# A change to a kernel

A Trainium2 kernel in raw Bass. Each change is traced through the code before it is run; then its result is given, and at the end why.

## The inputs

The reference program's inputs, by name, type and shape:

~~~text
L0_attn_x: float32 [2, 1024, 128]
L0_attn_Wq: float32 [128, 128]
L0_attn_bq: float32 [128]
L0_attn_Wk: float32 [128, 128]
L0_attn_bk: float32 [128]
L0_attn_Wv: float32 [128, 128]
L0_attn_bv: float32 [128]
L0_attn_Wa: float32 [16, 128]
L0_attn_ba: float32 [16]
L0_attn_Wb: float32 [16, 128]
L0_attn_bb: float32 [16]
L0_attn_conv_q: float32 [128, 1, 4]
L0_attn_conv_k: float32 [128, 1, 4]
L0_attn_conv_v: float32 [128, 1, 4]
L0_attn_Wo: float32 [128, 128]
L0_attn_bo: float32 [128]
L0_ffn_w_gate: float32 [352, 128]
L0_ffn_w_up: float32 [352, 128]
L0_ffn_w_down: float32 [128, 352]
L1_attn_Wqkv: float32 [128, 384]
L1_attn_bqkv: float32 [384]
L1_attn_Wproj: float32 [128, 128]
L1_attn_bproj: float32 [128]
L1_ffn_gate_w: float32 [128, 8]
L1_ffn_sh_gate: float32 [128, 256]
L1_ffn_sh_up: float32 [128, 256]
L1_ffn_sh_down: float32 [256, 128]
L1_ffn_rt_gate: float32 [8, 128, 256]
L1_ffn_rt_up: float32 [8, 128, 256]
L1_ffn_rt_down: float32 [8, 256, 128]
~~~

## The kernel

This version passes the check below. Parts that the changes do not touch are left out, as marked.

~~~python
import concourse.bass as bass
from concourse import mybir
from contextlib import ExitStack
F32 = mybir.dt.float32
BF16 = mybir.dt.bfloat16
I32 = mybir.dt.int32
ALU = mybir.AluOpType
ACT = mybir.ActivationFunctionType
AX = mybir.AxisListType
BATCH, SEQ, D = 2, 1024, 128
TOKENS = BATCH * SEQ
P = 128
TILES = TOKENS // P
BANK = 512
# ... lines 15 to 22 left out
SLOTS = TILES + EXPERTS
WIDE_ROW = D + 4
def wait(eng, sem, value):
    if not isinstance(value, int) or value > 0:
        eng.wait_ge(sem, value)
class Chain:
    def __init__(self, eng, sem):
        self.eng, self.sem, self.n = eng, sem, 0
# ... lines 31 to 34 left out
    def link(self, instruction):
        self.mark(instruction)
        self.eng.wait_ge(self.sem, self.n)
# ... lines 38 to 53 left out
    def sb(self, name, shape, dt=F32, ctx=None):
        return (ctx or self.ctx).enter_context(self.nc.sbuf_tensor(name, shape, dt))
    def ps(self, name, shape, dt=F32, ctx=None):
# ... lines 57 to 72 left out
class Norm:
# ... lines 74 to 85 left out
    def on_vector_stats(self, ch):
# ... lines 87 to 92 left out
        nc.vector.scalar_tensor_tensor(tmp[:, 4, :], tmp[:, 3, :], D / 4, tmp[:, 2, :], ALU.mult, ALU.add).then_inc(self.s_var, 1)
    def on_scalar(self, act):
        act.preload_act_table(ACT.Sqrt)
        act.wait_ge(self.s_var, 1)
        self.nc.scalar.activation(self.std[:, :], self.tmp[:, 4, :], ACT.Sqrt, bias=self.k.eps[:, 0:1], scale=1.0 / D).then_inc(self.s_std, 1)
# ... lines 98 to 100 left out
    def on_vector_apply(self, dve, at=0, count=TILES):
        dve.wait_ge(self.s_rstd, 1)
        for t in range(at, at + count):
            self.nc.vector.tensor_scalar(self.xn[:, t, :], self.k.x[:, t, :], self.mean[:, t:t + 1],
                                         self.rstd[:, t:t + 1], ALU.subtract, ALU.mult).then_inc(self.s_xn, 1)
class Quant:
# ... lines 107 to 119 left out
    def on_vector(self, ch, src, slot, s_y):
# ... lines 121 to 127 left out
        nc.vector.scalar_tensor_tensor(self.y[:, slot, :], xs, ONE_BELOW, magic, ALU.mult, ALU.add).then_inc(s_y, 1)
# ... lines 129 to 133 left out
class Prepare:
# ... lines 135 to 190 left out
    def on_scalar(self, act):
# ... lines 192 to 196 left out
        nc.scalar.copy(k.down_wT[0:KT[2][1], 2, :], self.turned[2][0:KT[2][1], 2 * D:3 * D]).then_inc(self.s_ready, 1)
def fp4_ffn(k, tag, a, rows_drams=None, moe=None, delta=None):
    nc = k.nc
    PAIRS = TILES // 2
# ... lines 201 to 203 left out
    with ExitStack() as ctx:
# ... lines 205 to 222 left out
        with nc.Block() as block:
# ... lines 224 to 232 left out
            def _(dve):
                chx, chh = Chain(dve, s_xdve), Chain(dve, s_hdve)
                def quantise_x(g):
                    wait(dve, ln.s_xn, (g + 1) * XTILES)
                    wait(dve, s_xq, g - 1)
                    qx.on_vector(chx, ln.xn[:, g * XTILES:(g + 1) * XTILES, :].rearrange("p t c -> p (t c)"), g % 2, s_xy)
                def quantise_h(j):
# ... lines 240 to 242 left out
                    wait(dve, s_hq, j - 1)
                    qh.on_vector(chh, h[:, :, :].rearrange("p s c -> p (s c)"), j % 2, s_hy)
                def residual(j):
                    dve.wait_ge(s_yd, j + 1)
                    xs = k.x[:, 2 * j:2 * j + 2, :].rearrange("p t c -> p (t c)")
                    nc.vector.scalar_tensor_tensor(xs, y[:, j % 2, 0:2 * D], 0.5, xs, ALU.mult, ALU.add).then_inc(s_res, 1)
# ... lines 249 to 275 left out
            def _(pool):
                def finish_x(g):
# ... lines 278 to 280 left out
                    wait(pool, s_xtp, g - 1)
                    qx.on_gpsimd_scale(xq[:, g % 2, :], g % 2).then_inc(s_xq, 1)
                def finish_h(j):
# ... lines 284 to 286 left out
                    wait(pool, s_tp, j)
# ... lines 288 to 299 left out
            def _(pe):
                def turn_x(g, evicted):
                    pe.wait_ge(s_xq, g + 1)
                    wait(pe, s_hqT, evicted)
                    wait(pe, s_xqT, g - 1)
# ... lines 305 to 307 left out
                def gate_up(j):
                    pe.wait_ge(s_xqT, j // 2 + 1)
                    wait(pe, s_h, j)
# ... lines 311 to 315 left out
                def turn_h(j):
                    pe.wait_ge(s_hq, j + 1)
                    pe.wait_ge(s_xqT, XG if j > 1 else XG - 1)
                    wait(pe, s_hqT, j)
# ... lines 320 to 323 left out
                def project(j):
                    pe.wait_ge(s_hqT, j + 1)
                    wait(pe, s_res, j - 1)
# ... lines 327 to 350 left out
            def _(act):
                def columns(g):
                    act.wait_ge(s_xtp, g + 1)
                    nc.scalar.copy(xqT[:, g * XTILES * P:(g + 1) * XTILES * P], tp[:, g % 2, :]).then_inc(s_xqT, 1)
                def gate(j):
                    act.wait_ge(s_gu, j + 1)
                    wait(act, s_h, j)
                    nc.scalar.activation(silu[:, :, :], gu[:, :, 0, 0:FF], ACT.Silu).then_inc(s_silu, 1)
                def hidden_columns(j):
                    act.wait_ge(s_tp, j + 1)
                    wait(act, s_yd, j)
                    nc.scalar.copy(hqT[:, :, 0:2, :].rearrange("p s t c -> p s (t c)"), tp[:, :, 0:2 * P])
                    nc.scalar.copy(hqT[0:KT[2][1], :, 2, :], tp[0:KT[2][1], :, 2 * P:3 * P]).then_inc(s_hqT, 1)
# ... lines 364 to 378 left out
HEADS = 16
DH = D // HEADS
TAPS = 4
CHUNK = 32
CHUNKS = SEQ // CHUNK
NC = BATCH * CHUNKS
PAIRS = CHUNK // 2
NORM_EPS = 1e-6
class Delta:
# ... lines 388 to 396 left out
        self.bias = k.sb("d_bias", [P, 5], ctx=ctx)
# ... lines 398 to 404 left out
    def on_sync(self, sp, w):
        for m, name in enumerate("qkv"):
            sp.dma_start(self.wT[:, m, :], w[f"w{name}T"]).then_inc(self.s_w, 16)
            sp.dma_start(self.bias[:, m:m + 1], w[f"b{name}"]).then_inc(self.s_w, 16)
            sp.dma_start(self.taps[:, m, :], w[f"conv_{name}"]).then_inc(self.s_w, 16)
        for m, name in enumerate("ab"):
            sp.dma_start(self.gT[:, m, :], w[f"w{name}T"]).then_inc(self.s_w, 16)
            sp.dma_start(self.bias[:, 3 + m:4 + m], w[f"b{name}"]).then_inc(self.s_w, 16)
        sp.dma_start(self.woT[:, :], w["woT"]).then_inc(self.s_w, 16)
        sp.dma_start(self.bo[:, :], w["bo"].to_broadcast([P, P])).then_inc(self.s_w, 16)
    def on_gpsimd(self, pool):
# ... lines 416 to 421 left out
        nc.gpsimd.affine_select(out=heads(self.same_head), in_=heads(self.same_head), compare_op=ALU.is_ge, fill=0.0, base=0,
                                pattern=[[-DH, HEADS], [0, DH]], channel_multiplier=1).then_inc(self.s_mask, 1)
        pool.wait_ge(self.s_mask, 3)
        nc.gpsimd.affine_select(out=heads(self.same_head), in_=heads(self.same_head), compare_op=ALU.is_ge, fill=0.0,
                                base=DH - 1, pattern=[[DH, HEADS], [0, DH]], channel_multiplier=-1).then_inc(self.s_mask, 1)
    def on_vector(self, dve):
# ... lines 428 to 430 left out
        nc.vector.tensor_reduce(self.channel[:, :], k.ident[:, :].rearrange("p (h e) -> p e h", e=DH), AX.X,
                                ALU.add).then_inc(self.s_maskv, 1)
# ... lines 433 to 437 left out
def delta_attention(k, delta):
    with ExitStack() as ctx:
# ... lines 440 to 445 left out
        with ExitStack() as inner:
# ... lines 447 to 451 left out
            first = k.sb("first", [P, PAIRS, DH, NC], ctx=inner)
# ... lines 453 to 458 left out
def delta_front(k, delta, qT, kT, decay, nab, bv):
# ... lines 460 to 462 left out
    NB = TOKENS // BANK
# ... lines 464 to 466 left out
    Q, K, V = 0, 1, 2
# ... lines 468 to 473 left out
    with ExitStack() as ctx:
# ... lines 475 to 495 left out
        with nc.Block() as block:
            @block.gpsimd
            def _(pool):
                nc.gpsimd.memset(pad[:, :, :, 0:LEAD], 0.0)
                nc.gpsimd.memset(pad[:, :, :, LEAD + SEQ:PAD], 0.0).then_inc(s_pad, 1)
# ... lines 501 to 506 left out
                for m in range(2):
                    nc.gpsimd.tensor_copy(gwide[:, m, :].rearrange("p (h d) -> p h d", d=DH),
                                          delta.gT[:, m, :].unsqueeze(2).to_broadcast([P, HEADS, DH])).then_inc(s_g, 1)
            @block.tensor
            def _(pe):
                def turn(g):
                    wait(pe, s_xT, g - 1)
# ... lines 514 to 517 left out
                def project(n):
                    m, c = PROJECTED[n]
                    wait(pe, s_xT, c + 1)
                    wait(pe, s_used, n - 3)
# ... lines 522 to 529 left out
                def value_conv(c):
                    b, o = c // PER_SEQ, c % PER_SEQ * BANK
                    pe.wait_ge(s_used, 2 * NB + PER_SEQ * (b + 1))
                    wait(pe, s_value, c - 1)
# ... lines 534 to 544 left out
                def key_factors(c):
                    pe.wait_ge(s_inv, 1)
                    wait(pe, s_fin, c - 1)
# ... lines 548 to 572 left out
            def _(act):
                def columns(g):
                    act.wait_ge(s_tp, g + 1)
                    nc.scalar.copy(xnT[:, g * BANK:(g + 1) * BANK], tp[:, g % 2, :]).then_inc(s_xT, 1)
                def projected(n):
# ... lines 578 to 580 left out
                    nc.scalar.activation(pad[:, m, b, LEAD + o:LEAD + o + BANK], ps[:, n % 4, :], ACT.Silu,
                                         bias=delta.bias[:, m:m + 1]).then_inc(s_used, 1)
# ... lines 583 to 595 left out
                def query(b):
                    act.wait_ge(s_cvq, b + 1)
                    to = qT[:, :, b * CHUNKS:(b + 1) * CHUNKS].rearrange("p t n -> p n t")
                    nc.scalar.activation(to, by_chunk(conv[:, Q, b, :]), ACT.Silu)
                def gate(n, to, bias):
                    act.wait_ge(s_pj, n + 1)
                    nc.scalar.activation(to, by_chunk(ps[:, n % 4, :]), ACT.Sigmoid, bias=bias).then_inc(s_used, 1)
# ... lines 603 to 631 left out
            def _(dve):
                ch = Chain(dve, s_dve)
                def tap(m, b, j):
                    dst, at = (conv_last[:, :], SEQ - BANK) if m == V else (conv[:, m, b, :], 0)
                    src, by = pad[:, m, b, at + j:SEQ + j], delta.taps[:, m, j:j + 1]
# ... lines 637 to 675 left out
def delta_scan(k, delta, hist, qT, kT, decay, nab, bv, qa, s1):
# ... lines 677 to 680 left out
    with ExitStack() as ctx:
# ... lines 682 to 711 left out
        with nc.Block() as block:
            @block.gpsimd
            def _(pool):
# ... lines 715 to 717 left out
                def decays(kind, p):
                    wait(pool, s_state[kind], p)
                    pool.wait_ge(s_aa, p + 1)
                    nc.gpsimd.tensor_tensor(decayed[:, kind], before(kind, p), spread(aa[:, p, :]), ALU.mult).then_inc(s_dec[kind], 1)
                def add_first(kind, p):
                    pool.wait_ge(s_dec[kind], p + 1)
                    pool.wait_ge(s_o1[kind], p + 1)
                    nc.gpsimd.tensor_tensor(decayed[:, kind], decayed[:, kind], outer1[:, kind], ALU.add).then_inc(s_added[kind], 1)
                nc.gpsimd.memset(start[:, OWN], 0.0).then_inc(s_init, 1)
                nc.gpsimd.tensor_copy(start[:, THROUGH], delta.channel[:, :].unsqueeze(2).to_broadcast([P, DH, NC])).then_inc(s_init, 1)
                def join_own(p):
                    pool.wait_ge(s_added[OWN], p + 1)
                    pool.wait_ge(s_o2[OWN], p + 1)
                    nc.gpsimd.tensor_tensor(hist[:, OWN, p], decayed[:, OWN], outer2_own[:, :, :], ALU.add).then_inc(s_state[OWN], 1)
# ... lines 732 to 745 left out
            def _(act):
                nc.scalar.copy(ga[:, :, 1, :], by_pair(decay[:, :, :])[:, :, 1, :]).then_inc(s_ga, 1)
                for p in range(PAIRS):
                    for kind in (THROUGH, OWN):
                        act.wait_ge(s_w[kind], p + 1)
                        nc.scalar.copy(s1[:, kind, p, :], sums[:, kind, 0, 0, :]).then_inc(s_kept[kind], 1)
# ... lines 752 to 759 left out
            def _(pe):
# ... lines 761 to 766 left out
                def add_rows(kind, p):
                    pe.wait_ge(s_prod[kind], p + 1)
                    wait(pe, s_kept[kind], p)
# ... lines 770 to 795 left out
            def _(dve):
                def product(kind, p):
                    dve.wait_ge(s_key, p + 1)
                    wait(dve, s_state[kind], p)
# ... lines 800 to 802 left out
                def weights(kind, p):
# ... lines 804 to 808 left out
                    if kind == OWN:
                        u = sums[:, kind, 2]
                        nc.vector.tensor_tensor(u, sums[:, kind, 1], bv[:, two, :], ALU.add).then_inc(s_ub, 1)
# ... lines 812 to 815 left out
                    nc.vector.tensor_tensor(wt[:, kind, 2, :], u[:, 1, :], wt[:, kind, 0, :], ALU.add).then_inc(s_w[kind], 1)
                def outers(kind, p):
# ... lines 818 to 821 left out
                    wait(dve, s_state[kind], p)
                    nc.vector.tensor_tensor(halves(second), halves(spread(wt[:, kind, 2, :])), key(p, 1),
                                            ALU.mult).then_inc(s_o2[kind], 1)
                def join_through(p):
                    dve.wait_ge(s_o2[THROUGH], p + 1)
                    dve.wait_ge(s_added[THROUGH], p + 1)
                    nc.vector.tensor_tensor(hist[:, THROUGH, p], decayed[:, THROUGH], outer2[:, THROUGH], ALU.add).then_inc(s_state[THROUGH], 1)
# ... lines 829 to 850 left out
                nc.vector.tensor_scalar(delta.q_norm[:, 1, :], delta.q_norm[:, 0, :], NORM_EPS, None, ALU.add).then_inc(s_qn, 1)
                dve.wait_ge(s_qn, 1)
                nc.vector.reciprocal(delta.q_scale[:, :], delta.q_norm[:, 1, :])
def delta_starts(k, delta, hist, first, qT, qa, nab, bv, decay, s1, qw, z, zT, za, zw):
# ... lines 855 to 858 left out
    with ExitStack() as ctx:
# ... lines 860 to 871 left out
        with nc.Block() as block:
            @block.gpsimd
            def _(pool):
                def first_weights(piece, step):
# ... lines 876 to 882 left out
                    elif step == 2:
                        pool.wait_ge(s_piece, 2 * piece + 1)
                        nc.gpsimd.tensor_tensor(own, own, of_first(bv[:, :, :]), ALU.add).then_inc(s_piece, 1)
# ... lines 886 to 895 left out
                nc.gpsimd.memset(first[:, 0], 0.0).then_inc(s_piece, 1)
# ... lines 897 to 929 left out
            def _(dve):
                def weigh_own(n):
                    p, second = n // 2, n % 2 or n == 2 * LAST
                    state = hist[:, 0, p]
                    to, by = (state, qT[:, 2 * p + 1, :]) if second else (first[:, p + 1], qa[:, p + 1, :])
# ... lines 935 to 947 left out
            def _(act):
                def transition(c):
                    if c >= 4:
                        act.wait_ge(s_chain, BATCH * (c - 3))
                    nc.scalar.copy(*spread(1, c)).then_inc(s_fin[1], 1)
                transition(0)
                transition(1)
                for c in range(CHUNKS):
# ... lines 956 to 960 left out
                    nc.scalar.copy(S[:, c % 2], psS[:, c % 2, 0:BATCH]).then_inc(s_S, 1)
                    if c - CHUNKS // 2 - 3 in EARLY_Z:
                        act.wait_ge(s_z, CHUNKS // 2)
                        nc.scalar.copy(*z_group(z, zT, c - CHUNKS // 2 - 3)).then_inc(s_early, 1)
def z_group(z, zT, c):
    at = slice(c * BANK // CHUNK, (c + 1) * BANK // CHUNK)
    return (zT[:, :, at].rearrange("p t n -> p n t"), z[:, c * BANK:(c + 1) * BANK].rearrange("p (n t) -> p n t", t=CHUNK))
def z_scaled(pool, k, zT, za, zw, decay, w1, c):
    at = slice(c * BANK // CHUNK, (c + 1) * BANK // CHUNK)
    first = lambda ap: ap[:, :, :].rearrange("p (q t) n -> p q t n", t=2)[:, :, 0, at]
# ... lines 971 to 974 left out
def delta_out(k, delta, hist, first, z, kT, decay, w1, qw, zT, za, zw, oT, spare):
    nc = k.nc
    NB = TOKENS // BANK
# ... lines 978 to 983 left out
    with ExitStack() as ctx:
# ... lines 985 to 994 left out
        with nc.Block() as block:
# ... lines 996 to 1002 left out
            def _(pe):
# ... lines 1004 to 1011 left out
                def dots(c):
                    to = z[:, c * BANK:c * BANK + BANK // 2]
                    nc.tensor.matmul(to, delta.same_head[:, :], qw[:, :, columns(c)], start=True, stop=False)
                    nc.tensor.matmul(to, delta.same_head[:, :], zw[:, :, columns(c)], start=False, stop=True).then_inc(s_dots, 1)
# ... lines 1016 to 1042 left out
            def _(dve):
                for n, c in enumerate(ORDER):
# ... lines 1045 to 1048 left out
                    if n >= 2:
                        wait(dve, s_o, n - 1)
# ... lines 1051 to 1053 left out
                    if n >= 1:
                        nc.vector.tensor_tensor(first[:, 1:, :, at], first[:, 1:, :, at], through[:, n % 2], ALU.add)
                        dve.wait_ge(s_weighed, n + 1)
                        nc.vector.tensor_tensor(hist[:, 0, :, :, at], hist[:, 0, :, :, at], late, ALU.add).then_inc(s_ready, 1)
# ... lines 1058 to 1061 left out
                    nc.vector.tensor_tensor(extra[:, n % 2, 0], extra[:, n % 2, 0], za[:, 0, at], ALU.add).then_inc(s_extra, 1)
# ... lines 1063 to 1071 left out
            def _(act):
                for c in LATE_Z:
                    nc.scalar.copy(*z_group(z, zT, c)).then_inc(s_z, 1)
                for n, c in enumerate(ORDER):
                    act.wait_ge(s_o, n + 1)
                    to = oT[:, c * BANK:(c + 1) * BANK].rearrange("p (n q t) -> p t q n", t=2, q=PAIRS)
# ... lines 1078 to 1120 left out
def moe_ffn(k, moe, rows_dram, result_dram, tag, out=None):
    with ExitStack() as ctx:
        which = k.sb(f"which{tag}", [P, SLOTS], I32, ctx=ctx)
        rows = k.sb(f"rows{tag}", [P, SLOTS, WIDE_ROW], ctx=ctx)
# ... lines 1125 to 1131 left out
def moe_front(k, moe, which, rows, rows_dram, s_rows, tag):
    nc = k.nc
    NB = TOKENS // BANK
    GROUP = BANK // P
    ET = [P, EXPERTS, TILES]
    with ExitStack() as ctx:
# ... lines 1138 to 1142 left out
        top, score, first, spot = (f(n, [P, TILES]) for n in ("top", "score", "first", "spot"))
# ... lines 1144 to 1162 left out
        with nc.Block() as block:
# ... lines 1164 to 1178 left out
            def _(pe):
# ... lines 1180 to 1190 left out
                def count():
# ... lines 1192 to 1232 left out
            def _(act):
                ln.on_scalar(act)
                act.preload_act_table(ACT.Sigmoid)
                for g in range(NB):
                    act.wait_ge(s_tp, g + 1)
                    nc.scalar.copy(xnT[:, g * BANK:(g + 1) * BANK], gu[:, g // 2, g % 2, :]).then_inc(s_xT, 1)
# ... lines 1239 to 1246 left out
            def _(dve):
# ... lines 1248 to 1253 left out
                def residual(c):
                    dve.wait_ge(s_y, c + 1)
                    xr = k.x[:, GROUP * c:GROUP * (c + 1), :].rearrange("p t c -> p (t c)")
                    nc.vector.scalar_tensor_tensor(xr, y[:, c % 2, :], 0.5, xr, ALU.mult, ALU.add).then_inc(s_res, 1)
# ... lines 1258 to 1306 left out
def moe_routed(k, moe, which, rows, result_dram, s_rows, tag, out):
    nc = k.nc
    with ExitStack() as ctx:
# ... lines 1310 to 1320 left out
        s_added, s_tx, s_xT, s_gu, s_silu, s_h, s_th, s_hT, s_y, s_res, s_stored, s_out = (k.sem(f"{n}{tag}") for n in names)
        s_back = [k.sem(f"s_back{n}{tag}") for n in range(4)]
        with nc.Block() as block:
            @block.sync
            def _(sp):
# ... lines 1326 to 1329 left out
                if out is not None:
                    for g in range(4):
                        sp.wait_ge(s_added, g + 1)
                        sp.dma_start(out.rearrange("b (t p) c -> p (b t) c", p=P)[:, 4 * g:4 * g + 4, :], k.x[:, 4 * g:4 * g + 4, :]
                                     ).then_inc(s_out, 16)
                    sp.wait_ge(s_out, 4 * 16)
            @block.tensor
            def _(pe):
                def to_columns(j):
# ... lines 1339 to 1341 left out
                    nc.tensor.transpose(tpx[:, j % 2, 0:P], rows[:, j, 0:D], k.ident[:, :]).then_inc(s_tx, 1)
# ... lines 1343 to 1381 left out
            def _(act):
                def columns(j):
# ... lines 1384 to 1386 left out
                    nc.scalar.copy(rowsT[:, j % 2, :], tpx[:, j % 2, 0:P]).then_inc(s_xT, 1)
                def hidden_columns(j):
# ... lines 1389 to 1391 left out
                    nc.scalar.copy(hT[:, j % 2, :], tph[:, j % 2, 0:INNER]).then_inc(s_hT, 1)
# ... lines 1393 to 1403 left out
            def _(dve):
# ... lines 1405 to 1416 left out
                for g in range(4):
                    dve.wait_ge(s_back[g], 16)
                    xr = k.x[:, 4 * g:4 * g + 4, :].rearrange("p t c -> p (t c)")
                    nc.vector.scalar_tensor_tensor(xr, back[:, 4 * g:4 * g + 4, :].rearrange("p t c -> p (t c)"), 0.5, xr,
                                                   ALU.mult, ALU.add).then_inc(s_added, 1)
# ... lines 1422 to 1425 left out
            def _(pool):
                for n in range(ROW_LOADS):
                    pool.wait_ge(s_rows[n], 16)
                for j in range(SLOTS):
                    pool.wait_ge(s_res, j + 1)
                    nc.gpsimd.indirect_dma_start(out=result_dram[:, :],
                                                 out_offset=bass.IndirectOffsetOnAxis(ap=rows[:, j, D:D + 1].bitcast(I32), axis=0),
# ... lines 1433 to 1439 stand in the diff
SCALE = float(DH) ** -0.5
MASKED = -1e30
BIG = 3e38
HALFQ = QT // 2
PLACE = [i if i < HALFQ else QT + HALFQ - 1 - i for i in range(QT)]
def queries_of(j, par):
    spots = sorted(PLACE[i] // 2 for i in range(j, QT) if PLACE[i] % 2 == par)
# ... lines 1447 to 1457 left out
MASKS = [[k for k, (j, par) in enumerate(item) if PLACE[j] % 2 == par] for item in ITEMS]
# ... lines 1459 to 1461 left out
GROUPS = ((0, 1), (1, 2), (2, 4), (4, 8), (8, 12), (12, 16))
EARLY = 3
def pieces_of(u):
    at, out = 0, []
# ... lines 1466 to 1496 left out
def causal_attention(k, w, parts_dram, tag="_c"):
    nc = k.nc
    NB = TOKENS // BANK
    NQK = 2 * NB
    RING = 4
    ring = ring_table()
    with ExitStack() as ctx:
        QA = k.sb("QA", [P, HEADS, SEQ], BF16, ctx=ctx)
        KA = k.sb("KA", [P, HEADS, SEQ], BF16, ctx=ctx)
        V = k.sb("V", [P, BATCH, QT, HEADS, DH + 1], ctx=ctx)
        wqkv = k.sb("c_wqkv", [P, 3 * D], ctx=ctx)
        wp = k.sb("c_wp", [P, D], ctx=ctx)
        bias = k.sb("c_bias", [P, 2], ctx=ctx)
# ... lines 1510 to 1516 left out
        rest = k.sb("qk_rest", [P, RING, BANK], ctx=ctx)
        parts = k.sb("qk_parts", [P, RING, PARTS, BANK], BF16, ctx=ctx)
# ... lines 1519 to 1524 left out
        ones = k.sb("c_ones", [PARTS, SEQ], BF16, ctx=ctx)
# ... lines 1526 to 1529 left out
        YT = k.sb("YT", [P, BATCH, SEQ], ctx=ctx)
        den = k.sb("c_den", [P, 2 * P], ctx=ctx)
        rec = k.sb("c_rec", [P, 2 * P], ctx=ctx)
        bank = k.ps("c_bank", [P, 8, BANK], ctx=ctx)
        ln = Norm(k, tag, ctx)
        O, tm = bank[:, 6, :], bank[:, 7, :].bitcast(BF16)
        (s_w, s_ldve, s_t, s_xT, s_qk, s_hi, s_rest, s_mid, s_lo, s_v, s_vcopy, s_set, s_fill, s_bias, s_ones, s_fresh) = (
            k.sem(n) for n in ("s_cw", "s_cldve", "s_ct", "s_cxT", "s_qk", "s_hi", "s_rest", "s_mid", "s_lo", "s_v",
                               "s_vcopy", "s_cset", "s_cfill", "s_cbias", "s_cones", "s_cfresh"))
        s_out = [k.sem(f"s_parts{r}") for r in range(RING)]
        s_gat = [k.sem(f"s_gather{g}") for g in range(len(GROUPS))]
        (s_mx, s_nm, s_neg, s_split, s_ms, s_tm, s_tme, s_row, s_st, s_pt, s_mk, s_av, s_ot, s_den, s_rec, s_bc, s_yn,
         s_y) = (
            k.sem(n) for n in ("s_mx", "s_nm", "s_neg", "s_split", "s_ms", "s_tm", "s_tme", "s_row", "s_st", "s_pt",
                               "s_mk", "s_av", "s_ot", "s_den", "s_crec", "s_bc", "s_yn", "s_cy"))
        s_yt = [k.sem("s_yt0"), k.sem("s_yt1")]
        s_sum = k.sem("s_csum")
        NOUT = 8
        def slot_of(x):
            return bank[:, 2 * ring[x][0]:2 * ring[x][0] + 2, :]
        def free_slot(eng, x):
# ... lines 1551 to 1556 stand in the diff
                sp.dma_start(wqkv[:, :], w["wqkv"]).then_inc(s_w, 16)
                for m in range(2):
                    sp.dma_start(bias[:, m:m + 1], w["bqkv"][m * D:(m + 1) * D].rearrange("(p a) -> p a", a=1)).then_inc(s_w, 16)
                sp.dma_start(wide[:, 0, :], w["bqkv"][2 * D:].rearrange("(a n) -> a n", a=1).to_broadcast([P, D])).then_inc(s_w, 16)
                sp.dma_start(wide[:, 1, :], w["bproj"].rearrange("(a n) -> a n", a=1).to_broadcast([P, D])).then_inc(s_w, 16)
                sp.dma_start(wp[:, :], w["wproj"]).then_inc(s_w, 16)
                sp.wait_ge(s_ones, 1)
                for b in range(BATCH):
                    o = HALFP * b + MAXROW
                    sp.dma_start(KA[o:o + PARTS, :, :], ones[:, :].unsqueeze(1).to_broadcast([PARTS, HEADS, SEQ])).then_inc(s_fill, 16)
# ... lines 1567 to 1587 stand in the diff
                        o = HALFP * b + MAXROW
                        sp.dma_start(QA[o:o + PARTS, h, :], nrows[b * PARTS * QT:(b + 1) * PARTS * QT, :]).then_inc(s_row, 16)
                def send_out(h):
                    sp.wait_ge(s_ot, h + 1)
                    for par in range(2):
                        for b in range(BATCH):
                            g = 2 * par + b
                            dst = YT[h * DH:(h + 1) * DH, b, :].rearrange("p (n two c) -> p two n c", two=2, c=P)[:, par]
                            sp.dma_start(dst, OT[32 * g:32 * g + DH, h % 2, :].rearrange("p (n c) -> p n c", c=P)).then_inc(s_yt[h % 2], 16)
                            sp.dma_start(den[h * DH + 2 * g:h * DH + 2 * g + 2, :], OT[32 * g + DH:32 * g + DH + 1, h % 2, :]
                                         ).then_inc(s_yt[h % 2], 16)
                rows = outs = 0
                for u in range(-1, HEADS * NST + 1):
# ... lines 1601 to 1607 stand in the diff
                        outs += 1
            @block.gpsimd
            def _(pool):
                nc.gpsimd.memset(ones[:, :], 1.0).then_inc(s_ones, 1)
                nc.gpsimd.memset(zeros[:, :], 0.0).then_inc(s_set, 1)
                nc.gpsimd.memset(zb[:, :], 0.0).then_inc(s_set, 1)
                nc.gpsimd.memset(fresh[:, :, :], -BIG).then_inc(s_fresh, 1)
                pool.wait_ge(s_fresh, 1)
                for p in range(HALFQ):
                    first = (2 * HALFQ + 1) * p
                    nc.gpsimd.memset(fresh[:, :, first], BIG).then_inc(s_fresh, 1)
                    nc.gpsimd.memset(fresh[:, :, first + p + 1], BIG).then_inc(s_fresh, 1)
                nc.gpsimd.memset(V[:, :, :, :, DH:DH + 1].rearrange("p b j h a -> p (b j h a)"), 1.0).then_inc(s_set, 1)
                nc.gpsimd.tensor_copy(sel[:, :, :, :], k.ident[:, :].rearrange("p (h s) -> p s h", s=DH).unsqueeze(3).to_broadcast(
                    [P, DH, HEADS, DH])).then_inc(s_set, 1)
                pool.wait_ge(s_set, 4)
                for n, base in enumerate((0, HALFP, -HALFP)):
# ... lines 1625 to 1629 left out
                for n, t in enumerate((idm, future)):
                    for half, s, shift in ((0, 0, 0), (0, 1, 1), (1, 0, 2), (1, 1, 0)):
                        at = slice(HALFP * half, HALFP * (half + 1))
                        nc.gpsimd.tensor_copy(t[at, s, :], shifted[at, 3 * n + shift, :]).then_inc(s_set, 1)
                def add_bias():
                    pool.wait_ge(s_w, 6 * 16)
                    pool.wait_ge(ln.s_xn, TILES)
                    nc.gpsimd.tensor_tensor(k.x[:, :, :], k.x[:, :, :], wide[:, 1, :].unsqueeze(1).to_broadcast([P, TILES, D]),
                                            ALU.add).then_inc(s_bias, 1)
                def split(h):
                    pool.wait_ge(s_neg, h + 1)
                    wait(pool, s_tm, h - 1)
# ... lines 1642 to 1647 left out
                    nc.gpsimd.tensor_tensor(q[:, :, 0, :], nm, z, ALU.add).then_inc(s_split, 1)
                    pool.wait_ge(s_split, 4 * h + 2)
                    nc.gpsimd.tensor_tensor(lf, nm, q[:, :, 0, :], ALU.subtract).then_inc(s_split, 1)
                    pool.wait_ge(s_split, 4 * h + 3)
                    nc.gpsimd.tensor_tensor(q[:, :, 1, :], lf, z, ALU.add).then_inc(s_split, 1)
                    pool.wait_ge(s_split, 4 * h + 4)
                    nc.gpsimd.tensor_tensor(q[:, :, 2, :], lf, q[:, :, 1, :], ALU.subtract).then_inc(s_ms, 1)
                def causal(u):
                    _, pieces = pieces_of(u)
                    starts = [pieces[m][3] + P * (PLACE[pieces[m][0]] // 2 - pieces[m][2]) for m in MASKS[u % NST]]
                    if starts:
                        pool.wait_ge(s_pt, u + 1)
                        for n, at in enumerate(starts):
# ... lines 1661 to 1664 left out
                rows = 0
                for u in range(-1, HEADS * NST):
                    while rows < (HEADS if u >= ENDED else maxima_due(u) // NMX):
                        split(rows)
                        if rows == 0:
                            add_bias()
                        rows += 1
                    if u >= 0:
                        causal(u)
            @block.vector
            def _(dve):
                ln.on_vector_stats(Chain(dve, s_ldve))
                ln.on_vector_rstd(dve)
# ... lines 1678 to 1684 stand in the diff
                    dve.wait_ge(s_hi, n + 1)
# ... lines 1686 to 1692 stand in the diff
                dve.wait_ge(s_set, 3)
                for g in range(4):
                    dve.wait_ge(s_v, g + 1)
                    b, j0 = g * 4 // QT, g * 4 % QT
                    nc.vector.tensor_tensor(V[:, b, j0:j0 + 4, :, 0:DH], bank[:, g, :].rearrange("p (j h d) -> p j h d", j=4, d=DH),
                                            wide[:, 0, :].rearrange("p (h d) -> p h d", d=DH).unsqueeze(1).to_broadcast([P, 4, HEADS, DH]),
                                            ALU.add).then_inc(s_vcopy, 1)
                dve.wait_ge(s_fresh, 1 + 2 * HALFQ)
                for m in range(HEADS * NMX):
                    h, n = m // NMX, m % NMX
                    if n == 0:
                        wait(dve, s_neg, h - 1)
# ... lines 1705 to 1707 left out
                    if n == NMX - 1:
                        dve.wait_ge(s_nm, m + 1)
                        wait(dve, s_ms, h - 1)
                        nc.vector.tensor_tensor_scan(runmax[:, h % 2].rearrange("p b n -> p (b n)"), fresh[:, :, :].rearrange("p b n -> p (b n)"),
                                                     blockmax[:, h % 2].rearrange("p b n -> p (b n)"), 0.0, ALU.max, ALU.min).then_inc(s_neg, 1)
                for r in range(2):
                    dve.wait_ge(s_yt[r], 16 * NOUT * HEADS // 2)
                nc.vector.reciprocal(rec[:, :], den[:, :]).then_inc(s_rec, 1)
                for b in range(BATCH):
                    for par in range(2):
# ... lines 1718 to 1720 left out
                        nc.vector.tensor_tensor(y, y, bank[:, g, :].rearrange("p (n c) -> p n c", c=P), ALU.mult).then_inc(s_yn, 1)
                dve.wait_ge(s_bias, 1)
                for g in range(4):
                    dve.wait_ge(s_y, g + 1)
                    xr = k.x[:, 4 * g:4 * g + 4, :].rearrange("p t c -> p (t c)")
                    nc.vector.tensor_tensor(xr, xr, bank[:, 4 + g, :], ALU.add).then_inc(s_sum, 1)
                    dve.wait_ge(s_sum, g + 1)
                    k.tile_stats(4 * g, 4)
            @block.scalar
            def _(act):
                def columns(c):
                    act.wait_ge(s_t, c + 1)
# ... lines 1733 to 1739 stand in the diff
                for n in range(NQK):
                    m, r = n % 2, n % RING
# ... lines 1742 to 1753 stand in the diff
                    nc.scalar.copy(nrows[:, :], tm[0:BATCH * PARTS * QT, 0:P]).then_inc(s_tme, 1)
                def copy_out(h):
                    act.wait_ge(s_av, (h + 1) * len(VALUES))
                    wait(act, s_yt[h % 2], 16 * NOUT * (h // 2))
                    nc.scalar.copy(OT[:, h % 2, :], O).then_inc(s_ot, 1)
                rows = outs = 0
                for u in range(-1, HEADS * NST + 1):
                    if 0 <= u < HEADS * NST:
# ... lines 1762 to 1765 left out
                    while rows < rows_due(u):
                        rows_out(rows)
                        rows += 1
# ... lines 1769 to 1772 left out
            def _(pe):
                def turn_tiles(c):
                    for t in range(4 * c, 4 * c + 4):
                        pe.wait_ge(ln.s_xn, t + 1)
                        o = PLACE[t % QT] % HALFQ * P
                        ins = nc.tensor.transpose(bank[:, c, o:o + P], ln.xn[:, t, :], k.ident[:, :])
                    ins.then_inc(s_t, 1)
                def project(c):
                    pe.wait_ge(s_xT, c + 1)
                    for m in range(2):
                        n = 2 * c + m
                        wait(pe, s_rest, n - RING + 1)
                        nc.tensor.matmul(bank[:, 4 + n % RING, :], wqkv[:, m * D:(m + 1) * D], xnT[:, c * BANK:(c + 1) * BANK],
                                         start=True, stop=True).then_inc(s_qk, 1)
                keep_busy(k, bank[:, 7, :], 4)
# ... lines 1788 to 1793 left out
                for t in range(TILES):
                    o = (t // QT * QT + PLACE[t % QT]) * P
                    ins = nc.tensor.matmul(bank[:, t // 4, (t % 4) * D:(t % 4 + 1) * D], xnT[:, o:o + P], wqkv[:, 2 * D:],
                                           start=True, stop=True)
                    if t % 4 == 3:
                        ins.then_inc(s_v, 1)
                pe.wait_ge(s_vcopy, 4)
                pe.wait_ge(s_rest, NQK)
                pe.wait_ge(s_set, 18)
                def group_of(h):
                    return next(g for g, (h0, h1) in enumerate(GROUPS) if h0 <= h < h1)
# ... lines 1805 to 1811 stand in the diff
                    for n, end in zip(starts, starts[1:] + [HALFQ]):
                        i, spot = blocks[n]
                        for b in range(BATCH):
                            at = slice(HALFP * b, HALFP * b + MAXROW)
                            ins = nc.tensor.matmul(out[:, b, n * P:end * P], QA[at, h, PLACE[i] * P:(PLACE[i] + 1) * P],
                                                   KA[at, h, spot * P:(spot + end - n) * P], start=True, stop=True, skip_group_check=True)
                    for n, (i, spot) in enumerate(blocks):
                        if spot == PLACE[i]:
                            for s in range(2):
                                for b in range(BATCH):
                                    at = slice(HALFP * b, HALFP * (b + 1))
# ... lines 1823 to 1825 left out
                def max_to_rows(h):
                    pe.wait_ge(s_ms, h + 1)
                    wait(pe, s_tme, h)
                    nc.tensor.transpose(tm[0:BATCH * PARTS * QT, 0:P], nparts[:, h % 2].rearrange("p b s i -> p (b s i)"),
                                        shifted[:, 0, :]).then_inc(s_tm, 1)
                def score_item(u):
# ... lines 1832 to 1838 left out
                    for j, par, f, o, n in pieces:
                        for b in range(BATCH):
                            at = slice(HALFP * b, HALFP * b + MAXROW + PARTS)
                            q = QA[at, h, :].rearrange("p (n two c) -> p two n c", two=2, c=P)[:, par, f:f + n // P, :]
                            ins = nc.tensor.matmul(out[:, b, o:o + n], KA[at, h, PLACE[j] * P:(PLACE[j] + 1) * P], q, start=True, stop=True)
                    ins.then_inc(s_st, 1)
                def value_group(a):
# ... lines 1846 to 1849 left out
                    if items[0] == 0:
                        wait(pe, s_ot, h)
# ... lines 1852 to 1859 left out
                for u in range(-1, HEADS * NST):
# ... lines 1861 to 1865 left out
                    while rows < rows_due(u):
                        max_to_rows(rows)
                        rows += 1
# ... lines 1869 to 1871 left out
                keep_busy(k, bank[:, 4, :], 9)
                pe.wait_ge(s_rec, 1)
                for b in range(BATCH):
                    for par in range(2):
                        g = 2 * par + b
                        for half in range(2):
                            ins = nc.tensor.matmul(bank[:, g, half * 2 * P:(half + 1) * 2 * P], sel[:, 2 * g + half].rearrange("p h d -> p (h d)"),
                                                   rec[:, :], start=True, stop=True)
                        ins.then_inc(s_bc, 1)
                pe.wait_ge(s_ot, HEADS)
                for t in range(TILES):
                    if t % QT == 0:
                        pe.wait_ge(s_yn, 2 * (t // QT + 1))
                    o = PLACE[t % QT] * P
                    ins = nc.tensor.matmul(bank[:, 4 + t // 4, (t % 4) * D:(t % 4 + 1) * D], YT[:, t // QT, o:o + P],
                                           wp[:, :], start=True, stop=True)
                    if t % 4 == 3:
                        ins.then_inc(s_y, 1)
def build_program(nc, a, out):
    with ExitStack() as ctx:
# ... lines 1892 to 1898 stand in the diff
            k.in_stage(fp4_ffn, "_f1", a, rows_drams, None, delta)
            k.in_stage(delta_attention, delta)
        moe = Moe(k, ctx)
        k.in_stage(fp4_ffn, "_f2", a, None, moe)
        k.in_stage(moe_ffn, moe, rows_drams[0], result_dram, "_m1")
        k.in_stage(causal_attention, a, parts_dram)
        k.in_stage(moe_ffn, moe, rows_drams[1], result_dram, "_m2", out)
def kernel(**inputs):
    import numpy as np
    import concourse.bacc as bacc
    from concourse.bass_utils import run_bass_kernel_spmd
    d0 = {n[len("L0_attn_"):]: np.asarray(v) for n, v in inputs.items() if n.startswith("L0_attn_")}
    arrays = {"x": d0["x"], "woT": d0["Wo"].T, "bo": d0["bo"].reshape(1, D)}
    for n in "qkv":
        arrays[f"w{n}T"] = d0[f"W{n}"].T
        arrays[f"b{n}"] = d0[f"b{n}"].reshape(D, 1)
        arrays[f"conv_{n}"] = d0[f"conv_{n}"].reshape(D, TAPS)
    for n in "ab":
        arrays[f"w{n}T"] = d0[f"W{n}"].T
# ... lines 1918 to 1925 stand in the diff
    nc = bacc.Bacc("TRN2", target_bir_lowering=False, num_devices=1)
    aps = {n: nc.dram_tensor(f"in_{n}", v.shape, mybir.dt.from_np(v.dtype), kind="ExternalInput").ap()
           for n, v in arrays.items()}
    out = nc.dram_tensor("out", (BATCH, SEQ, D), F32, kind="ExternalOutput").ap()
    build_program(nc, aps, out)
    r = run_bass_kernel_spmd(nc, [{f"in_{n}": v for n, v in arrays.items()}], core_ids=[0])
    return r.results[0]["out"]
~~~

## The check

Each version is built for the chip and then run in the instruction-level simulator with its race detector on. The run must end, and the outputs must be finite and agree with the reference within bounds. A version can fail by a data race, a semaphore race, a deadlock, NaN or inf, wrong values, a read of memory that it has not written, or a refusal by the build. The simulator fills memory that was never written with NaN and refuses most reads of bytes that still belong to an earlier tile. The race detector takes semaphore waits and drains, with what follows from them, as order. Queue order serves between TensorE's matmuls and transposes, except in the row-tile case below; on another engine it does not order a compute instruction's write after an earlier compute instruction's read, whatever the distance. It also counts as data races, when nothing orders them, two engines on one PSUM bank and 32-partition quadrant, reads included; two matmuls from different row tiles of one tiling mode into one bank and quadrant; and two Pool instructions in which different Q7 cores both read or both write the same 16 partitions, the cores being counted from each operand's start partition. A wait on an engine's compute instruction covers its earlier compute instructions. Most reads of SBUF or PSUM bytes last written under another tensor's name are refused, padding included.

## Change 1, to the kernel above

~~~diff
--- before.py
+++ after.py
@@ -1433,7 +1433,9 @@
                                                  in_=results[:, j, :], in_offset=None).then_inc(s_stored, 16)
 QT = SEQ // P
 PARTS = 3
-COPIES = (((0, 0, 3), (3, 0, 2), (5, 0, 1)), ((3, 0, 3), (0, 1, 1), (1, 0, 0)))
+SLOT = ((1, 0, 2), (0, 2, 1))
+STORED = (((0, 2), (1, 3)), ((0, 3), (0, 1)))
+GATHERED = (((0, 2), (0, 4)), ((2, 4), (0, 4)))
 PRODUCTS = 6
 MAXROW = PRODUCTS * DH
 HALFP = P // BATCH
@@ -1551,6 +1553,17 @@
             before = ring[x][1]
             if before is not None:
                 eng.wait_ge((s_pt, s_nm)[before[0]], before[1] + 1)
+        def all_stored(eng):
+            for r in range(RING):
+                eng.wait_ge(s_out[r], 16 * len(STORED[r % 2]) * NQK // RING)
+        def gather(eng, g, m):
+            h0, h1 = GROUPS[g]
+            for b in range(BATCH):
+                o, at = HALFP * b, slice(b * SEQ, (b + 1) * SEQ)
+                for first, end in GATHERED[m]:
+                    eng.dma_start((QA, KA)[m][o:o + (end - first) * DH, h0:h1, :],
+                                  parts_dram[m, first:end].rearrange("s (d h) t -> (s d) h t", h=HEADS)[:, h0:h1, at]).then_inc(s_gat[g], 16)
+                    o += (end - first) * DH
         with nc.Block() as block:
             @block.sync
             def _(sp):
@@ -1567,21 +1580,14 @@
                 for n in range(NQK):
                     c, m = n // 2, n % 2
                     sp.wait_ge(s_lo, n + 1)
-                    for s0, part, count in COPIES[m]:
-                        src = parts[:, n % RING, part:part + count, :] if count else parts[:, n % RING, part:part + 1, :].to_broadcast([P, 2, BANK])
-                        sp.dma_start(parts_dram[m, :, :, s0:s0 + (count or 2), c * BANK:(c + 1) * BANK].rearrange("h d s t -> (h d) s t"),
-                                     src).then_inc(s_out[n % RING], 16)
-                for r in range(RING):
-                    sp.wait_ge(s_out[r], 16 * len(COPIES[r % 2]) * NQK // RING)
-                def gather(g):
-                    h0, h1 = GROUPS[g]
-                    for b in range(BATCH):
-                        o, at = HALFP * b, slice(b * SEQ, (b + 1) * SEQ)
-                        for m, dst in enumerate((QA, KA)):
-                            sp.dma_start(dst[o:o + MAXROW, h0:h1, :], parts_dram[m, h0:h1, :, :, at].rearrange("h d s t -> (d s) h t")
-                                         ).then_inc(s_gat[g], 16)
+                    to = 0
+                    for first, end in STORED[m]:
+                        sp.dma_start(parts_dram[m, to:to + end - first, :, c * BANK:(c + 1) * BANK].rearrange("s p t -> p s t"),
+                                     parts[:, n % RING, first:end, :]).then_inc(s_out[n % RING], 16)
+                        to += end - first
+                all_stored(sp)
                 for g in range(EARLY):
-                    gather(g)
+                    gather(sp, g, 1)
                 def send_rows(h):
                     sp.wait_ge(s_tme, h + 1)
                     for b in range(BATCH):
@@ -1601,7 +1607,8 @@
                     while rows < rows_due(u):
                         send_rows(rows)
                         if EARLY + rows < len(GROUPS):
-                            gather(EARLY + rows)
+                            gather(sp, EARLY + rows, 0)
+                            gather(sp, EARLY + rows, 1)
                         rows += 1
                     while outs < outs_due(u):
                         send_out(outs)
@@ -1678,7 +1685,8 @@
                 ln.on_vector_apply(dve)
                 def low(n):
                     dve.wait_ge(s_mid, n + 1)
-                    nc.vector.tensor_tensor(parts[:, n % RING, 2, :], rest[:, n % RING, :], parts[:, n % RING, 1, :],
+                    hi, mid, lo = SLOT[n % 2]
+                    nc.vector.tensor_tensor(parts[:, n % RING, lo, :], rest[:, n % RING, :], parts[:, n % RING, mid, :],
                                             ALU.subtract).then_inc(s_lo, 1)
                 for n in range(NQK):
                     m = n % 2
@@ -1686,7 +1694,7 @@
                     if n >= RING:
                         dve.wait_ge(s_lo, n - RING + 1)
                     nc.vector.scalar_tensor_tensor(rest[:, n % RING, :], bank[:, 4 + n % RING, :], bias[:, m:m + 1],
-                                                   parts[:, n % RING, 0, :], ALU.add, ALU.subtract).then_inc(s_rest, 1)
+                                                   parts[:, n % RING, SLOT[m][0], :], ALU.add, ALU.subtract).then_inc(s_rest, 1)
                     if n >= 1:
                         low(n - 1)
                 low(NQK - 1)
@@ -1733,7 +1741,7 @@
                     nc.scalar.copy(xnT[:, c * BANK:(c + 1) * BANK], bank[:, c, :]).then_inc(s_xT, 1)
                 def middle(n):
                     act.wait_ge(s_rest, n + 1)
-                    nc.scalar.copy(parts[:, n % RING, 1, :], rest[:, n % RING, :]).then_inc(s_mid, 1)
+                    nc.scalar.copy(parts[:, n % RING, SLOT[n % 2][1], :], rest[:, n % RING, :]).then_inc(s_mid, 1)
                 ln.on_scalar(act)
                 act.wait_ge(s_w, 6 * 16)
                 columns(0)
@@ -1742,12 +1750,15 @@
                     if m == 0 and n // 2 + 1 < NB:
                         columns(n // 2 + 1)
                     act.wait_ge(s_qk, n + 1)
-                    wait(act, s_out[r], 16 * len(COPIES[m]) * (n // RING))
-                    nc.scalar.activation(parts[:, r, 0, :], bank[:, 4 + r, :], ACT.Identity, bias=bias[:, m:m + 1]).then_inc(s_hi, 1)
+                    wait(act, s_out[r], 16 * len(STORED[m]) * (n // RING))
+                    nc.scalar.activation(parts[:, r, SLOT[m][0], :], bank[:, 4 + r, :], ACT.Identity, bias=bias[:, m:m + 1]).then_inc(s_hi, 1)
                     if n >= 1:
                         middle(n - 1)
                 middle(NQK - 1)
                 act.preload_act_table(ACT.Exp)
+                all_stored(act)
+                for g in range(EARLY):
+                    gather(act, g, 0)
                 def rows_out(h):
                     act.wait_ge(s_tm, h + 1)
                     wait(act, s_row, 16 * BATCH * h)
@@ -1805,7 +1816,7 @@
                 def max_item(m):
                     h, blocks = m // NMX, BLOCKS[HALFQ * (m % NMX):HALFQ * (m % NMX + 1)]
                     if m % NMX == 0:
-                        pe.wait_ge(s_gat[group_of(h)], 16 * 2 * BATCH)
+                        pe.wait_ge(s_gat[group_of(h)], 16 * 2 * 2 * BATCH)
                     free_slot(pe, (1, m))
                     out = slot_of((1, m))
                     starts = [n for n in range(HALFQ) if n == 0 or blocks[n] != (blocks[n - 1][0], blocks[n - 1][1] + 1)]
@@ -1892,7 +1903,7 @@
         k = Kernel(nc, ctx)
         rows_drams = [nc.dram_tensor(f"sorted_rows{n}", (SLOTS * P, WIDE_ROW), F32, kind="Internal").ap() for n in range(2)]
         result_dram = nc.dram_tensor("routed_results", (TOKENS + SLOTS * P, D), F32, kind="Internal").ap()
-        parts_dram = nc.dram_tensor("qk_parts_dram", (2, HEADS, DH, PRODUCTS, TOKENS), BF16, kind="Internal").ap()
+        parts_dram = nc.dram_tensor("qk_parts_dram", (2, 4, D, TOKENS), BF16, kind="Internal").ap()
         k.ffn_weights(ctx)
         with ExitStack() as early:
             delta = Delta(k, early)
@@ -1918,8 +1929,12 @@
         arrays[f"b{n}"] = np.repeat(d0[f"b{n}"], DH).reshape(D, 1)
     for n in ("w_gate", "w_up", "w_down"):
         arrays[n] = inputs[f"L0_ffn_{n}"]
-    for n in ("Wqkv", "bqkv", "Wproj", "bproj"):
+    for n in ("Wproj", "bproj"):
         arrays[n.lower()] = inputs[f"L1_attn_{n}"]
+    for n in ("Wqkv", "bqkv"):
+        w = np.asarray(inputs[f"L1_attn_{n}"])
+        by_head = w[..., :2 * D].reshape(w.shape[:-1] + (2, HEADS, DH))
+        arrays[n.lower()] = np.concatenate([np.swapaxes(by_head, -1, -2).reshape(w.shape[:-1] + (2 * D,)), w[..., 2 * D:]], axis=-1)
     for n in ("gate_w", "sh_gate", "sh_up", "sh_down", "rt_gate", "rt_up", "rt_down"):
         arrays[n] = inputs[f"L1_ffn_{n}"]
     arrays = {n: np.ascontiguousarray(v) for n, v in arrays.items()}
~~~

### Trace

1. Hunks in order.
 - `COPIES` becomes `SLOT`, `STORED`, `GATHERED`. `PRODUCTS`, `MAXROW` (48) and `HALFP` (64) stay.
 - New helpers `all_stored(eng)` on `s_out[r]` and `gather(eng, g, m)`, which reads `parts_dram`, writes QA or KA and increments `s_gat[g]`.
 - sync: stores go to `parts_dram[m, slot, channel, token]`; early gathers only for m=1.
 - sync, later groups: both m.
 - vector: `low` and the `rest` operation index `parts` through SLOT.
 - scalar: `middle` and the hi activation index through SLOT, and the `s_out` wait uses STORED. After the Exp preload come `all_stored(act)` and the m=0 gathers.
 - tensor: the `s_gat` threshold doubles.
 - `parts_dram` shape becomes (2, 4, D, TOKENS).
 - host: the q and k columns of Wqkv and bqkv are permuted.

2. Do the six product rows still pair correctly? SLOT gives (hi, mid, lo) positions. For q, hi=1, mid=0, lo=2, so `parts` holds [mid, hi, lo]. For k, hi=0, mid=2, lo=1, giving [hi, lo, mid]. STORED for q copies 0:2 then 1:3, so DRAM holds [mid, hi, hi, lo]. STORED for k copies 0:3 then 0:1, giving [hi, lo, mid, hi]. GATHERED for q reads 0:2 then 0:4: mid, hi, mid, hi, hi, lo. For k it reads 2:4 then 0:4: mid, hi, hi, lo, mid, hi. The pairs are mm, hh, mh, hl, hm, lh. The old table had q = hi, mid, lo, hi, mid, hi against k = mid, hi, hi, hi, mid, lo, which is hm, mh, lh, hh, mm, hl. Both are the same set of six; only the fp32 summing order changes.

3. Does the channel order agree with the gather? The host reshapes the last axis to (2, HEADS, DH), swaps the last two and flattens, so column m*128 + d*16 + h holds head h, component d. The projection uses `wqkv[:, m * D:(m + 1) * D]` as the stationary operand, so output partition p = d*16 + h. The bias is loaded from `w["bqkv"][m * D:(m + 1) * D]`, permuted alike: for the 1-D bias `w.shape[:-1]` is empty and the result has 384 entries. Columns from 2*D on are concatenated unchanged, so V and `wide[:, 0, :]` keep their order. The gather splits `"s (d h) t -> (s d) h t"` with h=16, which matches d*16 + h. Merging s and d needs stride(s) = 8 * stride(d): 128*2048 = 262144 and 8*16*2048 = 262144. The view exists as one dimension. QA and KA both receive rows s*8 + d, so each component meets its own partner.

4. Shapes of the store. For n=0, m=0, c=0, the first pair writes `parts_dram[0, 0:2, :, 0:512]` viewed as [128, 2, 512] from `parts[:, 0, 0:2, :]`; the second writes 2:4 from slots 1:3. For n=1 they are [128, 3, 512] to 0:3 and [128, 1, 512] to 3:4. For n=7, c=3, tokens are 1536:2048 and the ring slot is 3. The last dimension is a contiguous 1 KiB run, and `parts` keeps partitions on dimension 0. No element of DRAM is named twice, and all four DRAM slots for every token are written before any gather of 0:4.

5. Shapes of the gather. For g=0, m=0, b=0, the source is [16, 1, 1024] into QA[0:16, 0:1, :], then o=16 and [32, 1, 1024] into QA[16:48]. For b=1, o starts at 64 and ends at 112. For g=5 the heads are 12:16 and rows are the same. The end at 48 equals MAXROW, so the KA ones rows (48:51 and 112:115) and the rows from `send_rows` do not overlap. There is no hole in 0:48 that a matmul would read unwritten. Descriptors are 2 KiB runs, at most 32*4 for one DMA, far from a count limit.

6. Is a slot of `parts` read before it is written? Trip n=0: scalar writes slot 1 and increments `s_hi`; vector waits `s_hi` 1 and reads `SLOT[0][0]` = 1, then writes `rest` and increments `s_rest`. `middle(0)` waits `s_rest` 1 and writes slot 0. `low(0)` waits `s_mid` 1, reads slot 0 and writes slot 2. Trip n=1: hi in 0, mid in 2, lo in 1, under the same waits. sync waits `s_lo` n+1; that increment follows mid, which follows hi, so all three slots are complete before the store.

7. Could reusing a ring slot overwrite data that a store still reads? At n=4, r=0, scalar waits `s_out[0]` for 16*2*1 = 32. Two stores of n=0 give exactly 32, and the stores for n=4 come only after `s_lo` 5, which needs this activation. So no later increment can fill the count. The Trainium skill's DMA page warns that two in-flight DMAs sharing a semaphore spoil intermediate values; here only the full sum is used. The later writes to mid and lo follow through `s_hi`, `s_rest` and `s_mid`.

8. `all_stored`: each r is used twice, so 16*2*8//4 = 64, and r%2 equals m because RING is even. Four stores raise each of `s_out[0..3]` to 64. The wait is the final value on both sync and scalar, so both engines' gathers follow all stores to DRAM, including those issued by the other queue. Issue order is not relied on here.

9. Is the shared `s_gat[g]` a semaphore race? For g below 3, sync adds 2 batches * 2 pieces * 16 = 64 for KA and scalar adds 64 for QA. For g of 3, 4, 5 sync adds both, 128. The tensor engine waits for 16*2*2*BATCH = 128, the complete total in either case. No subset satisfies it, so the arrival order of the two queues is irrelevant. `max_item` takes this wait at each head's first item, before reading QA and KA. The left-out opening of `score_item` cannot be read, but nothing printed lets a head's score run on another group.

10. Could the new wait on scalar hang? `all_stored(act)` stands after `middle(NQK - 1)`. The chain to 64 is `s_mid` 8, `low(7)`, `s_lo` 8, and sync's last stores. Vector's `low(7)` needs nothing scalar issues later. sync before its stores waits `s_ones`, which is not printed as produced by later scalar work. `all_stored(sp)` is not dependent on scalar's gathers either. Later, `rows_out(0)` waits for `s_tm`, which needs head 0 maxima and thus `s_gat[0]`; scalar issued its three QA groups before that. Group 3 arrives after `send_rows(0)`, needed only for head 4, and EARLY + rows reaches 5 at rows=2. The cycle does not close.

11. Engine legality: scalar may issue a plain DMA (HWDGE per the Trainium skill's DMA page); source and destination are both bf16, so no cast. The scalar activations before it write `parts`, not QA or KA. The preload does not touch those bytes. Names `first`, `end`, `to` are local in their functions, and `hi, mid, lo` are local in `low`. `COPIES` has no remaining printed use.

12. Weighing: pairing, permutation, slots, counts and ordering all agree. The riskiest new access is scalar's DMA into QA from bytes sync stored, closed by `eng.wait_ge(s_out[r], 16 * len(STORED[r % 2]) * NQK // RING)`, with the consumer closed by the 128 wait on `s_gat`. Left-out lines keep a small remainder of doubt. The forecast is a pass.

Verdict before the run: it passes the check (chance of passing: 90 in 100).

### Result

The version passed the check. It also gave the right result on a Trainium2 chip.

## Why change 1 passed

A near version failed with a semaphore race:

~~~text
SemaphoreRace: PE (I-8025) waits for semaphore $130 s_gather0 >= 64, which can be met by SP (I-6227) (incremented it to 16), Activation (I-7419) (incremented it to 32), SP (I-6228) (incremented it to 48), Activation (I-7420) (incremented it to 64) and also by Activation (I-7420) (incremented it to 64), SP (I-6229) (incremented it to 80), Activation (I-7421) (incremented it to 96), SP (I-6230) (incremented it to 112): on hardware the wait may pass after either.
~~~

From that version to this one:

~~~diff
--- before.py
+++ after.py
@@ -1817,5 +1817,5 @@
                     h, blocks = m // NMX, BLOCKS[HALFQ * (m % NMX):HALFQ * (m % NMX + 1)]
                     if m % NMX == 0:
-                        pe.wait_ge(s_gat[group_of(h)], 16 * 2 * BATCH)
+                        pe.wait_ge(s_gat[group_of(h)], 16 * 2 * 2 * BATCH)
                     free_slot(pe, (1, m))
                     out = slot_of((1, m))
~~~

The new layout makes eight DMAs per head group: two tensors, two batches and two pieces in `GATHERED[m]`, each adding 16 to `s_gat[g]`, 128 in all. For the first three groups they are split between two queues, `gather(sp, g, 1)` and `gather(act, g, 0)`. The easiest thing to miss was the tensor engine's threshold, which the kernel before the change kept at `16 * 2 * BATCH`, 64, right for its four DMAs per group. The line that holds is `pe.wait_ge(s_gat[group_of(h)], 16 * 2 * 2 * BATCH)`: 128 is the whole total, so no mix of arrivals short of all eight meets it.

The near version keeps 64. Its message shows `s_gather0 >= 64` met by SP I-6227 and I-6228 with Activation I-7419 and I-7420, while I-6229, I-6230 and I-7421 still raise it to 112. The wait could pass with pieces of QA or KA not yet landed. The deciding rule is the one behind the message: where the increments that the wait counts are DMAs', as here, an increment that the wait does not count must be ordered after the wait or after the increments that it counts. The Trainium skill's DMA page gives the reason on hardware: each of up to 16 engines posts its own increment, and two DMAs in flight on one semaphore can fill each other's count. The near version's effect on a chip was not run.

The trace in hindsight. The forecast was right. Step 9 decided it: 64 from sync and 64 from scalar for the first three groups, 128 from sync for the rest, against a wait of 128. The near version's message, with its 16-step climb by SP and Activation, bears that count out. The pairing in step 2, the strides of 262144 in step 3, the 32 and 64 on `s_out` in steps 7 and 8 and the row ranges in step 5 all recount. Step 9 rested on the left-out opening of `score_item`, and step 10 on left-out setup and due-time functions; the pass settles both doubts for the simulator, and the chip run gave the right result as well.

To carry over. When a change splits DMAs into more pieces or spreads them over two issuing queues on one semaphore, recount every increment per group and check that the consumer's wait equals the full total, or that each increment beyond it is ordered after the wait or after the increments that it counts.
